# A change to a kernel

A Trainium2 kernel in Tile. Each change is traced through the code before it is run; then its result is given, and at the end why.

## The inputs

From the reference program:

~~~python
kernel_name = 'mk_adj_seq_d2_adj_512_3ed22e'
def setup_inputs(seed: int = 0):
    np.random.seed(seed)
    _w = jnp.asarray
    def _rec_inputs():
        import jax
        import jax.numpy as jnp
        _gk = jax.random.key(seed)
        x = 7.22e-05 + 1 * jax.random.normal(jax.random.fold_in(_gk, 1), (64, 256, 512), jnp.float32)
        _a = jax.random.bernoulli(jax.random.fold_in(_gk, 2), 0.03125, (64, 256, 256))
        _a = jnp.logical_or(_a, jnp.swapaxes(_a, -1, -2))
        _a = jnp.logical_or(_a, jnp.eye(256, dtype=bool))
        _af = _a.astype(jnp.float32)
        adj = _af
        return x, adj
    x, adj = _rec_inputs()
    def _L0_gnn_setup():
        import jax, jax.numpy as jnp
        import numpy as np
        BS, N, H = (8, 2048, 512)
        NEG_INF = -1000000000.0
        LEAKY_SLOPE = 0.01
        key = jax.random.key(seed)
        ks = jax.random.split(key, 8)
        feats = jax.random.normal(ks[0], (BS, N, H), dtype=jnp.float32)
        adj = jax.random.randint(ks[1], (BS, N, N), 0, 2).astype(jnp.float32)
        adj = jnp.maximum(adj, jnp.eye(N, dtype=jnp.float32)[None])
        s = 1.0 / np.sqrt(H)
        return {'feats': feats, 'adj_mat': adj, 'fc_w': jax.random.normal(ks[2], (H, H), dtype=jnp.float32) * s, 'fc_b': jax.random.normal(ks[3], (H,), dtype=jnp.float32) * s, 'q_w': jax.random.normal(ks[4], (1, H), dtype=jnp.float32) * s, 'q_b': jax.random.normal(ks[5], (1,), dtype=jnp.float32) * s, 'k_w': jax.random.normal(ks[6], (1, H), dtype=jnp.float32) * s, 'k_b': jax.random.normal(ks[7], (1,), dtype=jnp.float32) * s}
    _L0_gnn_all = _L0_gnn_setup()
    _L0_gnn_in = {k: v for k, v in _L0_gnn_all.items() if k in ('fc_w', 'fc_b', 'q_w', 'q_b', 'k_w', 'k_b', )}
    del _L0_gnn_all
    def _L1_gnn_setup():
        import jax, jax.numpy as jnp
        import numpy as np
        NUM_HEADS = 8
        EPS = 1e-09
        key = jax.random.key(seed)
        ks = jax.random.split(key, 8)
        B, N, D = (2, 2048, 512)
        s = 1.0 / np.sqrt(D)
        x = jax.random.normal(ks[0], (B, N, D), dtype=jnp.float32)
        adjacency = jax.random.uniform(ks[1], (B, N, N), dtype=jnp.float32)
        W_q = jax.random.normal(ks[2], (D, D), dtype=jnp.float32) * s
        W_k = jax.random.normal(ks[3], (D, D), dtype=jnp.float32) * s
        W_v = jax.random.normal(ks[4], (D, D), dtype=jnp.float32) * s
        b_q = jnp.zeros((D,), jnp.float32)
        b_k = jnp.zeros((D,), jnp.float32)
        b_v = jnp.zeros((D,), jnp.float32)
        w_g = jax.random.normal(ks[5], (2 * D,), dtype=jnp.float32) * (1.0 / np.sqrt(2 * D))
        b_g = jnp.zeros((), jnp.float32)
        return {'x': x, 'adjacency': adjacency, 'W_q': W_q, 'b_q': b_q, 'W_k': W_k, 'b_k': b_k, 'W_v': W_v, 'b_v': b_v, 'w_g': w_g, 'b_g': b_g}
    _L1_gnn_all = _L1_gnn_setup()
    _L1_gnn_in = {k: v for k, v in _L1_gnn_all.items() if k in ('W_q', 'b_q', 'W_k', 'b_k', 'W_v', 'b_v', 'w_g', 'b_g', )}
    del _L1_gnn_all
    return {
        "x": x,
        "adj": adj,
        "L0_gnn_fc_w": _L0_gnn_in["fc_w"],
        "L0_gnn_fc_b": _L0_gnn_in["fc_b"],
        "L0_gnn_q_w": _L0_gnn_in["q_w"],
        "L0_gnn_q_b": _L0_gnn_in["q_b"],
        "L0_gnn_k_w": _L0_gnn_in["k_w"],
        "L0_gnn_k_b": _L0_gnn_in["k_b"],
        "L1_gnn_W_q": _L1_gnn_in["W_q"],
        "L1_gnn_b_q": _L1_gnn_in["b_q"],
        "L1_gnn_W_k": _L1_gnn_in["W_k"],
        "L1_gnn_b_k": _L1_gnn_in["b_k"],
        "L1_gnn_W_v": _L1_gnn_in["W_v"],
        "L1_gnn_b_v": _L1_gnn_in["b_v"],
        "L1_gnn_w_g": _L1_gnn_in["w_g"],
        "L1_gnn_b_g": _L1_gnn_in["b_g"],
    }
~~~

## The kernel

This version passes the check below. Parts that the changes do not touch are left out, as marked.

~~~python
from contextlib import ExitStack
import concourse.bass as bass
import concourse.tile as tile
from concourse import act_sets
from concourse import mybir
from concourse.bass import ts
from concourse.masks import make_identity
from concourse._compat import with_exitstack
F32 = mybir.dt.float32
I32 = mybir.dt.int32
AF = mybir.ActivationFunctionType
ALU = mybir.AluOpType
AX = mybir.AxisListType
ENGINES = {getattr(mybir.EngineType, e) for e in ("PE", "DVE", "Activation", "Pool", "SP")}
P = 128
LOWEST = -3.4028234663852886e38
R_LOW, R_HIGH = 1e-20, 1e25
@with_exitstack
def kernel_body(
    ctx: ExitStack,
    tc: tile.TileContext,
    x: bass.AP,
# ... lines 23 to 38 left out
):
    nc = tc.nc
    NB, N, D = x.shape
    NH = 8
    HD = D // NH
    B = 32
    RS = P // 4
    NC = D // P
    TPG = N // P
    GP = 2
    T = GP * TPG
    TOK = GP * N
    NG = NB // GP
    SCALE = 1.0 / HD**0.5
    HALF = D // 2
# ... lines 54 to 56 left out
    const = ctx.enter_context(tc.tile_pool(name="const", bufs=1))
# ... lines 58 to 63 left out
    ident = const.tile([P, P], F32, tag="ident", name="ident")
    make_identity(nc, ident)
    eps = const.tile([P, 1], F32, tag="eps", name="eps")
    nc.gpsimd.memset(eps, 1e-9)
    minus = const.tile([P, 1], F32, tag="minus", name="minus")
    nc.gpsimd.memset(minus, -1.0)
    def column(src, tag, pool=const, q=nc.sync):
        t = pool.tile([P, NC], F32, tag=tag, name=tag)
        q.dma_start(t, src.rearrange("(c p) -> p c", p=P))
        return t
    def row(src, tag, pool=const):
        n = src.shape[0]
        t = pool.tile([P, n], F32, tag=tag, name=tag)
        nc.sync.dma_start(t, src.unsqueeze(0).to_broadcast([P, n]))
        return t
    def weights(src, tag, pool):
        t = pool.tile([P, NC, D], F32, tag=tag, name=tag)
        nc.sync.dma_start(t, src.rearrange("(c p) d -> p c d", p=P))
        return t
    def transposed_weights(w, pool, psum, copy):
        t = pool.tile([P, NC, D], F32, tag="fcT", name="fcT")
        for hc in range(NC):
            pt = psum.tile([P, 512], F32, tag="bank", name=f"pfc_{hc}")
            for oc in range(NC):
                nc.tensor.transpose(pt[:, ts(oc, P)], w[:, oc, ts(hc, P)], ident)
            copy(t[:, hc, :], pt)
        return t
    wk_row = const.tile([P, D], F32, tag="wk_row", name="wk_row")
    wq_row = const.tile([P, D], F32, tag="wq_row", name="wq_row")
    kqc = const.tile([P, 1], F32, tag="kqc", name="kqc")
    NR = 4
    recip0 = const.tile([P, NG, T], F32, tag="recip0", name="recip0")
    recip1 = const.tile([P, NR, GP, NC, N // B], F32, tag="recip1", name="recip1")
    def fast():
        main = ExitStack()
        with main:
            one = main.enter_context(tc.tile_pool(name="one", bufs=1))
            wts = main.enter_context(tc.tile_pool(name="wts", bufs=1))
            two = main.enter_context(tc.tile_pool(name="two", bufs=2))
            four = main.enter_context(tc.tile_pool(name="four", bufs=4))
            six = main.enter_context(tc.tile_pool(name="six", bufs=6))
            ps = main.enter_context(
                tc.tile_pool(name="ps", bufs=4, space=bass.MemoryType.PSUM)
            )
            psc = main.enter_context(
                tc.tile_pool(name="psc", bufs=2, space=bass.MemoryType.PSUM)
            )
            def bank(name):
                return ps.tile([P, 512], F32, tag="bank", name=name)
            def pair(name):
                return psc.tile([P, 2, 512], F32, tag="pair", name=name)
            dram = main.enter_context(
                tc.tile_pool(name="dram", bufs=2, space=bass.MemoryType.DRAM)
            )
            drams = main.enter_context(
                tc.tile_pool(name="drams", bufs=4, space=bass.MemoryType.DRAM)
            )
            def load_adj(g):
                a_sb = one.tile([P, TPG, GP * N // B, B], F32, tag="adj", name=f"adj_{g}")
                src = af[ts(g, TOK), :].rearrange(
                    "(b r) (j q c) -> q r j b c", r=B, q=P // B, c=B
                )
                for q in range(P // B):
                    nc.sync.dma_start(a_sb[q * B : (q + 1) * B], src[q])
                return a_sb
            def load_x(g):
                x_sb = one.tile([P, T, D], F32, tag="x", name=f"x_{g}")
                nc.sync.dma_start(x_sb, xf[ts(g, TOK), :].rearrange("(t p) d -> p t d", p=P))
                return x_sb
            ones = const.tile([P, 2, RS], F32, tag="ones", name="ones")
# ... lines 134 to 136 left out
            every = const.tile([P, P], F32, tag="every", name="every")
# ... lines 138 to 141 left out
            fc_nat = one.tile([P, T, D], F32, tag="xT", name="fc_nat")
            for c in range(NC):
                nc.scalar.dma_start(fc_nat[:, c, :], fc_w[ts(c, P), :])
            def rows_of_chunks(vectors, name, tag):
                t = one.tile([NC * len(vectors), P], F32, tag=tag, name=name)
                for n, v in enumerate(vectors):
                    nc.sync.dma_start(t[n * NC : (n + 1) * NC, :], v.rearrange("(c p) -> c p", p=P))
                return t
# ... lines 150 to 155 left out
            cols_0 = const.tile([P, 3 * NC], F32, tag="cols_0", name="cols_0")
            cols_1 = const.tile([P, 2 * NC], F32, tag="cols_1", name="cols_1")
            qw_col, kw_col, fcb_col = (cols_0[:, ts(n, NC)] for n in range(3))
            bq_col, bv_col = (cols_1[:, ts(n, NC)] for n in range(2))
            def columns(rows, cols, name):
                n = rows.shape[0]
                pt = bank(name)
                nc.tensor.transpose(pt[:, 0:n], rows, ident[0:n, 0:n])
                nc.vector.tensor_copy(cols, pt[:, 0:n])
# ... lines 165 to 168 left out
            def rows_of_x():
                pr = bank("rows_qk")[0:2, :]
                for oc in range(NC):
                    nc.tensor.matmul(
                        pr, lhsT=cols_0[:, oc : oc + NC + 1 : NC], rhs=fc_nat[:, oc, :],
                        start=(oc == 0), stop=(oc == NC - 1),
                    )
                rows = one.tile([2, D], F32, tag="junk", name="rows_qk_sb")
                nc.scalar.copy(rows, pr)
                return rows
            def spread_rows(rows):
                for n, dst in enumerate((wq_row, wk_row)):
                    pt = bank(f"row_{n}")
                    nc.tensor.matmul(
                        pt, lhsT=ident[0:2, n : n + 1].to_broadcast([2, P]), rhs=rows,
                        start=True, stop=True,
                    )
                    nc.scalar.copy(dst, pt)
            def constant():
                both = two.tile([P, NC], F32, tag="c", name="qk_col")
                part = two.tile([P, 2, T], F32, tag="kq", name="qk_fcb")
# ... lines 190 to 200 left out
            def constants_of_projections():
# ... lines 202 to 210 left out
                rows = two.tile([P, HALF], F32, tag="xt", name="pc_rows")
                nc.scalar.copy(rows, pc)
                def add():
                    pt = bank("pct")
                    for m in range(2):
                        nc.tensor.transpose(pt[:, ts(m, P)], rows[:, ts(m, P)], ident)
                    cols = pt[:, 0 : 2 * P].rearrange("p (m n r) -> p n m r", m=2, r=RS)
                    for n, col in enumerate((bq_col, bq_col, bv_col, bv_col)):
                        half = col[:, ts(n % 2, 2)]
                        nc.vector.tensor_tensor(half, half, cols[:, n, :, 0], ALU.add)
                    nc.vector.tensor_tensor(bv_col, bv_col, fcb_col, ALU.add)
                return add
            def block(w, r, c):
                return w[:, 2 * r : 2 * r + 2, c * HALF : (c + 1) * HALF]
            def blocks_of_weights(w, name):
                a11, a12, a21, a22 = (block(w, f, o) for o, f in ((0, 0), (0, 1), (1, 0), (1, 1)))
                s = wts.tile([P, 3, 2, HALF], F32, tag=f"{name}_s", name=f"{name}_s")
                a_w[name] = {1: a11, 2: a12, 3: s[:, 2], 4: a22, 5: a21, 6: s[:, 0], 7: s[:, 1]}
                return [
                    lambda: nc.vector.tensor_tensor(s[:, 1], a11, a21, ALU.subtract),
                    lambda: nc.vector.tensor_tensor(a21, a21, a22, ALU.add),
                    lambda: nc.vector.tensor_tensor(s[:, 0], a21, a11, ALU.subtract),
                    lambda: nc.vector.tensor_tensor(s[:, 2], a12, s[:, 0], ALU.subtract),
                ]
            def blocks_of_tokens(xT, name):
                b11, b12, b21, b22 = (block(xT, f, k) for f, k in ((0, 0), (0, 1), (1, 0), (1, 1)))
                s = one.tile([P, 4, 2, N], F32, tag="tb", name=name)
                sums = ((b12, b11), (b22, s[:, 0]), (b22, b12), (b21, s[:, 1]))
                def issue(n):
                    nc.vector.tensor_tensor(s[:, n], *sums[n], ALU.subtract)
                return {1: b11, 2: b21, 3: b22, 4: s[:, 3], 5: s[:, 0], 6: s[:, 1], 7: s[:, 2]}, issue
            def blocks_of_x1(xp, name):
                def by_pieces(b):
                    return b.rearrange("p (a n m) -> p a n m", a=P // B, m=B)
                def by_chunks(b):
                    return b.rearrange("p (t c n) -> p c t n", t=TPG, c=2)
                def place(b):
                    return b.rearrange("p (n a m) -> p a n m", a=P // B, m=B)
                b11, b12, b21, b22 = (xp[:, f, k] for f, k in ((0, 0), (0, 1), (1, 0), (1, 1)))
                s = one.tile([P, 4, TPG * HALF], F32, tag="tb", name=name)
# ... lines 251 to 253 left out
                xc = one.tile([P, 3, TPG * HALF], F32, tag="xT", name=f"{name}_c")
                def issue(n):
                    nc.vector.tensor_tensor(t[n], *sums[n], ALU.subtract)
                def copy(n):
                    nc.scalar.copy(place(xc[:, n]), (given[0], given[2], given[3])[n])
                def moving(b):
                    return b.rearrange("p (a t c m) -> p c t a m", a=P // B, t=TPG, m=B)
# ... lines 261 to 265 left out
            class Product:
                scores = False
                def __init__(self, name, a, b, out, rows, bias=None):
                    self.name, self.a, self.b, self.out = name, a, b, out
                    self.rows, self.bias = rows, bias
# ... lines 271 to 285 left out
                def fresh(self, n, scores=False):
                    name = f"{self.name}_{n}"
                    dst = (pair(name)[:, 0] if scores else bank(name)).rearrange(
                        "p (m k) -> p m k", m=2
                    )
                    self.add(n, dst, True)
                    return dst
                def read(self, dst, src, o):
                    if self.bias is None:
                        nc.scalar.copy(dst, src)
                        return
                    for m in range(2):
                        nc.scalar.activation(
                            dst[:, m], src[:, m], AF.Identity,
                            bias=self.bias[:, 2 * o + m : 2 * o + m + 1],
                        )
                def keep(self, src, o, n):
                    s = four.tile([P, 2, HALF], F32, tag="s", name=f"{self.name}_s{n}")
                    self.read(s, src, o)
                    return s
                def sum(self, o, k, src, s):
                    nc.vector.tensor_tensor(self.out(o, k), src, s, ALU.add)
                def p1(self):
                    self.r = self.fresh(1)
                def keep_1(self):
                    self.s1 = self.keep(self.r, 0, 1)
                def p2(self):
                    self.r1 = self.fresh(2)
                def sum_00(self):
                    self.sum(0, 0, self.r1, self.s1)
                def p6(self):
                    self.add(6, self.r, False)
                    self.s2 = self.keep(self.r, 1, 2)
                def p7(self):
                    self.r2 = self.fresh(7, self.scores)
                def p5(self):
                    self.add(5, self.r, False)
                    self.s4 = self.keep(self.r, 1, 4)
                def sum_11(self):
                    self.sum(1, 1, self.r2, self.s4)
                def p3(self):
                    self.add(3, self.r, False)
                    self.read(self.out(0, 1), self.r, 0)
                def p4(self):
                    self.add(4, self.r2, False)
                def sum_10(self):
                    self.sum(1, 0, self.r2, self.s2)
            class Mixed(Product):
                def __init__(self, name, a, b, out, r):
                    super().__init__(name, a, b, out, True)
                    self.recip = r
                def keep(self, src, o, n):
                    k = n // 4
                    s = four.tile([P, 2, HALF], F32, tag="s", name=f"{self.name}_s{n}")
                    for m in range(2):
                        nc.scalar.mul(s[:, m], src[:, m], self.recip[:, TPG * k + m : TPG * k + m + 1])
                    nc.gpsimd.tensor_tensor(s, s, self.out(o, k), ALU.add)
                    return s
                def sum(self, o, k, src, s):
                    dst = self.out(o, k)
                    for m in range(2):
                        nc.vector.scalar_tensor_tensor(
                            dst[:, m], src[:, m], self.recip[:, TPG * k + m : TPG * k + m + 1],
                            s[:, m], ALU.mult, ALU.add,
                        )
                def p3(self):
                    self.add(3, self.r, False)
                def sum_01(self):
                    self.sum(0, 1, self.r, self.out(0, 1))
            def dot_rows(src, w_row, init, dst, name):
                junk = one.tile([P, D], F32, tag="junk", name=name)
                nc.vector.tensor_tensor_reduce(
                    out=junk, in0=src, in1=w_row, scale=1.0, scalar=init,
                    op0=ALU.mult, op1=ALU.add, accum_out=dst,
                )
            v_all = one.tile([P, T, D], F32, tag="v", name="v")
            class Group:
                def __init__(self, g):
                    self.g = g
                    self.kq = two.tile([P, 2, T], F32, tag="kq", name=f"kq_{g}")
                def load_adj(self):
                    self.a = load_adj(self.g)
                def load_x(self):
                    self.x = load_x(self.g)
                def dot_k(self, t):
                    dot_rows(
                        self.x[:, t, :], wk_row, kqc, self.kq[:, 0, t : t + 1], f"jk_{self.g}_{t}"
                    )
                def dot_q(self, t):
                    dot_rows(
                        self.x[:, t, :], wq_row, 0.0, self.kq[:, 1, t : t + 1], f"jq_{self.g}_{t}"
                    )
                def adjt(self, mask=False):
                    g = self.g
                    self.am = two.tile([P, TPG, GP, N], F32, tag="am", name=f"am_{g}")
                    self.e0 = one.tile([P, TPG, GP, N], F32, tag="e0", name=f"e0_{g}")
                    flat = "p j g i -> p (j g i)"
                    am, e0 = self.am.rearrange(flat), self.e0.rearrange(flat)
                    nc.vector.transpose(am, self.a.rearrange("p j b c -> p (j b c)"))
                    if mask:
                        nc.vector.tensor_scalar(e0, am, 1.0, 1e9, ALU.subtract, ALU.mult)
                def mask(self):
                    flat = "p j g i -> p (j g i)"
                    am, e0 = self.am.rearrange(flat), self.e0.rearrange(flat)
                    nc.scalar.activation(e0, am, AF.Identity, bias=minus)
                    nc.scalar.mul(e0, e0, 1e9)
                def add_eps(self):
                    am = self.am.rearrange("p j g i -> p (j g i)")
                    nc.scalar.activation(am, am, AF.Identity, bias=eps)
                def queries(self):
                    pt = bank(f"qrow_{self.g}")
                    for t in range(T):
                        nc.tensor.transpose(
                            pt[:, ts(t, P)], self.kq[:, 1, t : t + 1].to_broadcast([P, P]),
                            ident,
                        )
                    self.qrow = one.tile([P, P, T], F32, tag="qrow", name=f"qrow_{self.g}")
                    nc.scalar.copy(self.qrow.rearrange("p n t -> p t n"), pt.rearrange("p (t n) -> p t n", t=T))
                def spread(self):
                    q = dram.tile([TOK], F32, tag="q", name=f"q_{self.g}")
                    nc.sync.dma_start(q.rearrange("(p t) -> p t", p=P), self.kq[:, 1, :])
                    self.qrow = one.tile([P, P, T], F32, tag="qrow", name=f"qrow_{self.g}")
                    nc.sync.dma_start(
                        self.qrow.rearrange("p n t -> p (n t)"),
                        q.unsqueeze(0).to_broadcast([P, TOK]),
                    )
                def weights(self, jc):
                    e = self.e0[:, jc].rearrange("p g i -> p (g i)")
                    for gr in range(GP):
                        t = gr * TPG + jc
                        eg = self.e0[:, jc, gr].rearrange("p (t n) -> p t n", t=TPG)
                        nc.vector.scalar_tensor_tensor(
                            eg, self.qrow[:, :, ts(gr, TPG)].rearrange("p n t -> p t n"),
                            self.kq[:, 0, t : t + 1], eg, ALU.add, ALU.add,
                        )
                    nc.vector.scalar_tensor_tensor(e, e, 0.01, e, ALU.mult, ALU.max)
                    nc.scalar.activation(e, e, AF.Exp)
                def add_tiles(self):
                    self.es0 = two.tile([P, TOK], F32, tag="xt", name=f"es0_{self.g}")
                    e0, es0 = self.e0, self.es0.rearrange("p (g i) -> p g i", g=GP)
                    nc.vector.tensor_tensor(es0, e0[:, 0], e0[:, 1], ALU.add)
                def parts_0(self):
                    turned = two.tile([P, TOK], F32, tag="xt", name=f"es0t_{self.g}")
                    self.part0 = one.tile([P, TOK // B], F32, tag="part0", name=f"part0_{self.g}")
                    nc.vector.transpose(turned, self.es0)
                    nc.vector.tensor_reduce(
                        self.part0, turned.rearrange("p (m c) -> p m c", c=B), AX.X, ALU.add
                    )
                def recip(self):
                    pt = bank(f"rc_{self.g}")[:, 0 : TOK // B]
                    nc.tensor.matmul(pt, lhsT=every, rhs=self.part0, start=True, stop=True)
                    tot = one.tile([P, T], F32, tag="tot0", name=f"tot0_{self.g}")
                    for q in range(P // B):
                        rows = slice(q * B, (q + 1) * B)
                        nc.scalar.copy(
                            tot[rows, :], pt[rows, :].rearrange("p (t q) -> p q t", q=P // B)[:, q]
                        )
                    nc.vector.reciprocal(recip0[:, self.g, :], tot)
                def sums(self):
                    sm = bank(f"sm0_{self.g}")[:, 0:P]
                    for jc in range(TPG):
                        for t in range(T):
                            gr, ic = divmod(t, TPG)
                            nc.tensor.matmul(
                                sm[ts(t, RS), :], lhsT=ones[:, 0, :], rhs=self.e0[:, jc, gr, ts(ic, P)],
                                start=(jc == 0), stop=(jc == TPG - 1), tile_position=(0, t * RS),
                            )
                    self.sms = one.tile([P, P], F32, tag="sms", name=f"sms_{self.g}")
                    nc.scalar.copy(self.sms, sm)
                def recip_of_sums(self):
                    pt = bank(f"rc_{self.g}")[:, 0:P]
                    nc.tensor.transpose(pt, self.sms, ident)
                    nc.vector.reciprocal(
                        recip0[:, self.g, :], pt.rearrange("p (t r) -> p t r", t=T)[:, :, 0]
                    )
                def mix(self, c):
                    g = self.g
                    if c == 0:
                        def of_tokens(src):
                            return lambda o, k: src[
                                :, TPG * k : TPG * (k + 1), o * HALF : (o + 1) * HALF
                            ]
                        self.yT = one.tile([P, NC, TOK], F32, tag="xT", name=f"yT_{g}")
                        b, self.ysum = blocks_of_tokens(self.yT, f"tb_{g}")
                        self.pf = Mixed(
                            f"pf_{g}", "fc", b, of_tokens(self.x), recip0[:, g, :]
                        )
                    y = bank(f"y_{g}_{c}")
                    for gr in range(GP):
                        for j in range(TPG):
                            nc.tensor.matmul(
                                y[:, ts(gr, N)], lhsT=self.x[:, gr * TPG + j, ts(c, P)],
                                rhs=self.e0[:, j, gr, :],
                                start=(gr == 0 and j == 0), stop=(gr == GP - 1 and j == TPG - 1),
                                skip_group_check=True,
                            )
                    nc.scalar.copy(self.yT[:, c, :], y)
                def features_first(self):
                    g = self.g
                    xT = one.tile([P, NC, TOK], F32, tag="qT", name=f"xT_{g}")
# ... lines 486 to 498 left out
                    def product(t):
                        pp = bank(f"fp_{g}_{t}")
                        for c in range(NC):
                            nc.tensor.matmul(
                                pp, lhsT=xT[:, c, ts(t, P)], rhs=fcT[:, c, :],
                                start=(c == 0), stop=(c == NC - 1),
                            )
                        nc.scalar.copy(fp[:, t, :], pp)
# ... lines 507 to 545 left out
                def begin(self):
                    g = self.g
                    def to(dst):
                        return lambda o, k: block(dst, o, k)
                    def to_v(o, k):
                        return self.v[:, TPG * k : TPG * (k + 1), o * HALF : (o + 1) * HALF]
                    self.d = {}
                    self.x1T = one.tile([P, 2, GP, TPG * HALF], F32, tag="x1T", name=f"x1T_{g}")
                    self.c = two.tile([P, T], F32, tag="c", name=f"c_{g}")
                    self.qT = one.tile([P, NC, TOK], F32, tag="qT", name=f"qT_{g}")
                    self.kT = one.tile([P, NC, TOK], F32, tag="kT", name=f"kT_{g}")
# ... lines 557 to 562 left out
                def send(self, o, k):
                    x1 = self.x[:, TPG * k : TPG * (k + 1), o * HALF : (o + 1) * HALF]
                    xt = two.tile([P, TPG * HALF], F32, tag="xt", name=f"xt_{self.g}_{o}{k}")
                    nc.vector.transpose(
                        xt.rearrange("p (q n m) -> p n q m", q=P // B, m=B), x1
                    )
                    d = drams.tile([P, TPG * HALF], F32, tag="x1", name=f"xd_{self.g}_{o}{k}")
                    nc.sync.dma_start(d, xt)
                    self.d[o, k] = d
                def fetch_by_act(self, o, k):
                    self.fetch(o, k, nc.scalar)
                def fetch_by_both(self, o, k):
                    self.fetch(o, k, two_queues=True)
                def fetch(self, o, k, queue=nc.sync, two_queues=False):
                    src = self.d[o, k].rearrange("(a r) (q n) -> q r a n", r=B, q=P // B)
                    dst = self.x1T[:, o, k].rearrange("(q r) (a n) -> q r a n", r=B, a=P // B)
                    for q in range(P // B):
                        (nc.scalar if two_queues and q % 2 else queue).dma_start(dst[q], src[q])
                def x1t(self, t):
                    pt = bank(f"x1Tp_{self.g}_{t}")
                    for c in range(NC):
                        nc.tensor.transpose(pt[:, ts(c, P)], self.x[:, t, ts(c, P)], ident)
                    for f in range(2):
                        x1T = self.x1T[:, f, t // TPG].rearrange(
                            "p (a t c m) -> p t c a m", a=P // B, t=TPG, m=B
                        )
                        nc.scalar.copy(
                            x1T[:, t % TPG],
                            pt[:, ts(f, HALF)].rearrange("p (c a m) -> p c a m", c=2, m=B),
                        )
                def keys(self, t):
                    dot_rows(
                        self.x[:, t, :], wgc_row, 0.0, self.c[:, t : t + 1], f"jc_{self.g}_{t}"
                    )
                def residual(self, gr):
                    self.xv = one.tile([P, NC, N], F32, tag="oTs", name=f"xv_{self.g}_{gr}")
                    for c in range(NC):
                        nc.scalar.activation(
                            self.xv[:, c].rearrange("p (t a m) -> p t a m", t=TPG, m=B),
                            self.x1T[:, c // 2, gr].rearrange(
                                "p (a t c m) -> p c t a m", a=P // B, t=TPG, m=B
                            )[:, c % 2],
                            AF.Identity,
                            bias=bv_col[:, c : c + 1],
                        )
                def turn_residual(self, gr):
                    if gr == 0:
                        self.xb = {}
                    self.xb[gr] = two.tile([P, NC * N], F32, tag="xb", name=f"xb_{self.g}_{gr}")
                    nc.vector.transpose(self.xb[gr], self.xv.rearrange("p c i -> p (c i)"))
                def scores(self, u):
# ... lines 614 to 616 left out
                    for jc in range(TPG):
                        t = gr * TPG + jc
                        sc = pair(f"sc_{g}_{u}_{jc}").rearrange("p a (b i) -> p a b i", b=2)
                        for pr in range(2):
                            for par in range(2):
                                rows = slice(par * HD, (par + 1) * HD)
                                nc.tensor.matmul(
                                    sc[:, par, pr, :],
                                    lhsT=self.kT[rows, 2 * hg + pr, ts(t, P)],
                                    rhs=self.qT[rows, 2 * hg + pr, ts(gr, N)],
                                    start=True,
                                    stop=True,
                                )
                        if g == NG - 1 and u == 3:
                            if jc == 0:
                                last = one.tile([P, 2, 2, 2, N], F32, tag="x", name="e_last")
                            e = last[:, jc]
                        else:
                            e = six.tile([P, 2, 2, N], F32, tag="e", name=f"e_{g}_{u}_{jc}")
                        nc.scalar.activation(e, sc, AF.Exp, bias=self.c[:, t : t + 1], scale=SCALE)
                        self.e[u, jc] = e
                def factor(self, u, jc):
                    ef = self.e[u, jc].rearrange("p a b i -> p (a b) i")
                    nc.vector.tensor_tensor(
                        ef, ef,
                        self.am[:, jc, u // 2, :].unsqueeze(1).to_broadcast([P, 4, N]), ALU.mult,
                    )
                def both(self, u):
                    self.esum[u] = two.tile([P, 2, 2, N], F32, tag="es", name=f"es_{self.g}_{u}")
                    nc.vector.tensor_tensor(self.esum[u], self.e[u, 0], self.e[u, 1], ALU.add)
                def attend(self, gr):
                    g = self.g
                    self.oTs[gr] = one.tile([P, 2, 512], F32, tag="oTs", name=f"oTs_{g}_{gr}")
                    for hg in range(2):
                        po = bank(f"oT_{g}_{gr}_{hg}")
                        oT = po.rearrange("p (r i) -> p r i", r=2)
                        for pr in range(2):
                            for jc in range(TPG):
                                for par in range(2):
                                    h = 4 * hg + 2 * pr + par
                                    nc.tensor.matmul(
                                        oT[par * HD : (par + 1) * HD, pr, :],
                                        lhsT=self.v[:, gr * TPG + jc, ts(h, HD)],
                                        rhs=self.e[2 * gr + hg, jc][:, par, pr, :],
                                        start=(jc == 0),
                                        stop=(jc == TPG - 1),
                                    )
                        nc.scalar.copy(self.oTs[gr][:, hg, :], po)
                def parts(self, u):
                    g, (gr, hg), nb = self.g, divmod(u, 2), NC * N // B
                    if hg == 0:
                        self.part = two.tile([P, 2, nb], F32, tag="part", name=f"part_{g}_{gr}")
                    pool, tag = ((two, "osb"), (one, "e0"), (one, "e0"), (one, "adj"))[u]
                    turned = pool.tile([P, NC * N], F32, tag=tag, name=f"est_{g}_{u}")
                    nc.vector.transpose(turned, self.esum[u].rearrange("p a b i -> p (a b i)"))
                    nc.vector.tensor_reduce(
                        self.part[:, hg, :], turned.rearrange("p (m c) -> p m c", c=B),
                        AX.X, ALU.add,
                    )
                def totals(self, gr, dst):
                    half = NC * N // B // 2
                    for par in range(2):
                        nc.tensor.matmul(
                            dst[par * HD : (par + 1) * HD, :].rearrange("p (a m) -> p a m", a=2),
                            lhsT=every[:, 0:HD], rhs=self.part[:, :, par * half : (par + 1) * half],
                            start=True, stop=True, skip_group_check=True,
                        )
                    self.tot = dst
                def totals_1(self):
                    self.totals(1, bank(f"tot_{self.g}_1")[:, 0 : NC * N // B])
                def totals_0(self):
                    self.totals(0, bank(f"tot_{self.g}_0")[:, 0 : NC * N // B])
                def ratios(self, gr):
                    self.rs = recip1[:, self.g % NR, gr]
                    nc.vector.reciprocal(self.rs.rearrange("p m b -> p (m b)"), self.tot)
                def sums_1(self, gr):
                    g = self.g
                    sm = bank(f"sm_{g}_{gr}")[:, 0:N]
                    for hg in range(2):
                        for n in range(4):
                            nc.tensor.matmul(
                                sm[ts(n, RS), :], lhsT=ones[:, hg, :],
                                rhs=self.esum[2 * gr + hg][:, n // 2, n % 2, :],
                                start=(hg == 0), stop=(hg == 1), tile_position=(0, n * RS),
                                skip_group_check=True,
                            )
                    self.sms1[gr] = two.tile([P, N], F32, tag="xt", name=f"sms1_{g}_{gr}")
                    nc.scalar.copy(self.sms1[gr], sm)
                def sums_of_e(self, gr):
                    g = self.g
                    sm = bank(f"sm_{g}_{gr}")[:, 0:N]
                    for hg in range(2):
                        for jc in range(TPG):
                            for n in range(4):
                                nc.tensor.matmul(
                                    sm[ts(n, RS), :], lhsT=ones[:, hg, :],
                                    rhs=self.e[2 * gr + hg, jc][:, n // 2, n % 2, :],
                                    start=(hg == 0 and jc == 0), stop=(hg == 1 and jc == TPG - 1),
                                    tile_position=(0, n * RS), skip_group_check=True,
                                )
                    self.sms1[gr] = two.tile([P, N], F32, tag="xt", name=f"sms1_{g}_{gr}")
                    nc.scalar.copy(self.sms1[gr], sm)
                def turn(self, gr):
                    g = self.g
                    self.osb[gr] = two.tile([P, NC * N], F32, tag="osb", name=f"osb_{g}_{gr}")
                    nc.vector.transpose(self.osb[gr], self.oTs[gr].rearrange("p a i -> p (a i)"))
                def ratios_r(self, gr):
                    g, nb = self.g, N // B
                    rc = two.tile([P, 2, nb], F32, tag="rc", name=f"rc_{g}_{gr}")
                    nc.vector.reciprocal(rc, self.st.rearrange("p (b c) -> p c b", c=B)[:, 0:2, :])
                    rs = recip1[:, g % NR, gr].rearrange("p (h n) b -> p h n b", h=2)
                    nc.vector.tensor_copy(rs, rc.unsqueeze(2).to_broadcast([P, 2, 2, nb]))
                    for q in range(4):
                        m = q ^ 1
                        nc.vector.tensor_copy(
                            rs[q * B : (q + 1) * B, :, m % 2, :], rc[m * B : (m + 1) * B]
                        )
                    self.rs = recip1[:, g % NR, gr]
                def divide(self, gr):
                    nb, rs = N // B, self.rs
                    blocks = self.osb[gr].rearrange("p (m c) -> p m c", c=B)
                    nc.vector.tensor_tensor(
                        blocks, blocks,
                        rs.rearrange("p m b -> p (m b)").unsqueeze(2).to_broadcast(
                            [P, NC * nb, B]
                        ), ALU.mult,
                    )
                def complete(self, gr):
                    nc.vector.tensor_tensor(self.osb[gr], self.osb[gr], self.xb[gr], ALU.add)
                def ratios_t(self, gr):
                    self.st = one.tile([P, N], F32, tag="sms1", name=f"st_{self.g}_{gr}")
                    nc.vector.transpose(self.st, self.sms1[gr])
                def finish(self, gr):
                    g, nb = self.g, N // B
                    self.osb[gr] = two.tile([P, NC * N], F32, tag="osb", name=f"osb_{g}_{gr}")
                    for hg in range(2):
# ... lines 753 to 755 left out
                        nc.vector.tensor_tensor(
                            blocks, blocks,
                            self.rs[:, ts(hg, 2)].rearrange("p n b -> p (n b)").unsqueeze(2).to_broadcast(
                                [P, 2 * nb, B]
                            ), ALU.mult,
                        )
                        nc.vector.tensor_tensor(o, o, self.xb[gr][:, ts(hg, 512)], ALU.add)
                    self.store(gr, 2 * (nc.sync, nc.scalar) if gr else 4 * (nc.sync,))
                def store(self, gr, queues=4 * (nc.sync,)):
                    dst = of[ts(self.g * GP + gr, N), :].rearrange(
                        "(b r) (n q c) -> q r n b c", r=B, q=P // B, c=B
                    )
                    src = self.osb[gr].rearrange("p (n b c) -> p n b c", n=NC, c=B)
                    for q in range(P // B):
                        queues[q].dma_start(dst[q], src[q * B : (q + 1) * B])
            def in_range(lo, hi, name):
                n0, n1 = (hi - lo) * T, (hi - lo) * GP * NC * N // B
                ok = one.tile([P, n0 + n1], F32, tag="junk", name=f"ok_{name}")
                for src, a, b in ((recip0[:, lo:hi].rearrange("p g t -> p (g t)"), 0, n0),
                                  (recip1[:, lo % NR : lo % NR + hi - lo].rearrange(
                                      "p g a h b -> p (g a h b)"), n0, n0 + n1)):
                    nc.vector.tensor_scalar(ok[:, a:b], src, R_LOW, None, ALU.is_ge)
                    nc.vector.scalar_tensor_tensor(
                        ok[:, a:b], src, R_HIGH, ok[:, a:b], ALU.is_le, ALU.mult
                    )
                okp = const.tile([P, 1], F32, tag=f"okp_{name}", name=f"okp_{name}")
                nc.vector.tensor_reduce(okp, ok, AX.X, ALU.min)
                if "all" in checked:
                    nc.vector.tensor_tensor(okp, okp, checked["all"], ALU.min)
                checked["all"] = okp
            def attention_and_layer_0(D, A, F, X, check):
                A("scores:0")
                D("attend:1 totals_1")
                F("add_tiles")
                A("scores:1 factor:0:0 factor:0:1 pv.sum_11 pv.p3 pv.p4")
                D("ratios:1 turn:1")
                F("parts_0")
                A("factor:1:0 factor:1:1 pv.sum_10 both:0 both:1")
                check()
                F("mix:0 mix:1 ysum:0 recip")
                D("divide:1 complete:1 store:1")
                A("residual:1")
                F("mix:2 mix:3 ysum:1 ysum:2 ysum:3")
                A("parts:0")
                F("pf.p1 pf.keep_1 pf.p2 pf.p6 pf.sum_00 begin send:0:0 fetch:0:0")
                A("turn_residual:1 parts:1")
                F("pf.p7 pf.p5")
                A("scores:2 attend:0 totals_0")
                F("pf.sum_11 send:1:1 fetch:1:1")
                A("factor:2:0 factor:2:1 turn:0")
                F("pf.p3 pf.sum_01 send:0:1 pq.p1 pq.keep_1 copy:0 fetch_by_both:0:1")
                A("ratios:0 both:2")
                F("pf.p4 pf.sum_10 send:1:0")
                A("scores:3")
                F("fetch:1:0")
                A("factor:3:0")
                F("pk.p1 pk.keep_1 pv.p1 pv.keep_1")
            def check_ranges():
                in_range(NG - NR // 2, NG, "last")
                pk = bank("pok")
                nc.tensor.transpose(pk[0:1, 0:P], checked["all"], ident)
                def flag_ready():
                    oks = one.tile([1, 2], F32, tag="oks", name="oks")
                    nc.vector.tensor_reduce(oks[:, 0:1], pk[0:1, 0:P], AX.X, ALU.min)
                    nc.vector.tensor_copy(flag, oks[:, 0:1])
                return flag_ready
            checked = {}
            def step(d, a, f, n, check):
                def of(group):
                    def issue(pieces):
                        for piece in pieces.split():
                            name, *args = piece.split(":")
                            if group is None:
                                continue
                            target = group
                            if "." in name:
                                part, name = name.split(".")
                                target = getattr(group, part)
                            getattr(target, name)(*map(int, args))
                    return issue
                D, A, F, X = of(d), of(a), of(f), of(n)
                X("load_adj")
                if a is not None:
                    attention_and_layer_0(D, A, F, X, check)
                else:
                    f.features_first()
                    F("pq.p1 pq.keep_1 copy:0 pk.p1 pk.keep_1 pv.p1 pv.keep_1")
                F("xsum:0 xsum:1 xsum:2 pq.p6 keys:2 keys:3 keys:0 keys:1")
                X("load_x")
                A("factor:3:1 both:3")
                F("pq.p7 pq.p2 pq.sum_00 xsum:3 pq.p5 pk.p6 pq.sum_11 pq.p3")
                A("divide:0")
                X("dot_q:0 dot_q:1 dot_q:2 dot_q:3 spread")
                F("pq.p4 pq.sum_10 copy:1 copy:2")
                A("complete:0 store:0 parts:2")
                if n is None:
                    A("parts:3")
                F("pk.p7 pk.p5 pk.sum_11 residual:0")
# ... lines 854 to 858 left out
                F("turn_residual:0")
                if n is None:
                    A("attend:1 totals_1 ratios:1 turn:1 divide:1 complete:1 store:1")
                    F("residual:1 turn_residual:1")
                    F("pv.p2 scores:0 pv.p6 pv.sum_00 factor:0:0 factor:0:1 scores:1 both:0 pv.p7")
                    F("factor:1:0 factor:1:1 both:1 scores:2 pv.p5 sums_1:0 scores:3 pv.sum_11")
                    F("ratios_t:0 ratios_r:0 factor:2:0 factor:2:1 pv.p3 pv.p4 factor:3:0 pv.sum_10")
                    F("factor:3:1 attend:0 finish:0 sums_of_e:1 attend:1")
                    F("ratios_t:1 ratios_r:1 finish:1")
                    check_ranges()()
# ... lines 869 to 888 left out
                    def check():
                        if d is not None and (d.g % NR == NR - 1 or d.g == NG - NR // 2 - 1):
                            in_range(d.g // NR * NR, d.g + 1, f"{d.g}")
                    step(d, a, f, n, check)
                    d, a, f = a, f, n
    def general(pool):
# ... lines 895 to 904 left out
        with tc.tile_pool(name="gwps", bufs=2, space=bass.MemoryType.PSUM) as wps:
            fcT = transposed_weights(fc_nat, pool, wps, nc.vector.tensor_copy)
        with tc.For_i(0, NG, 1) as g, ExitStack() as stack:
            one = stack.enter_context(tc.tile_pool(name="gone", bufs=1))
            ps = stack.enter_context(
                tc.tile_pool(name="gps", bufs=4, space=bass.MemoryType.PSUM)
            )
            def bank(name):
                return ps.tile([P, 512], F32, tag="gbank", name=name)
            def tile_of(shape, name):
                return one.tile([P, *shape], F32, tag=name, name=name)
# ... lines 916 to 920 left out
            def transposed(src, name):
                dst = tile_of([NC, TOK], name)
                for c in range(NC):
                    pt = bank(f"{name}p{c}")
                    for t in range(T):
                        nc.tensor.transpose(pt[:, ts(t, P)], src[:, t, ts(c, P)], ident)
                    nc.vector.tensor_copy(dst[:, c, :], pt)
                return dst
            def product(dst, lhsT, rhs):
                for c in range(NC):
                    nc.tensor.matmul(
                        dst, lhsT=lhsT(c), rhs=rhs(c), start=(c == 0), stop=(c == NC - 1)
                    )
            def dots(src, w_row, init, name):
                dst = tile_of([T], name)
                for t in range(T):
                    junk = tile_of([D], "gjunk")
                    nc.vector.tensor_tensor_reduce(
                        out=junk, in0=src[:, t, :], in1=w_row, scale=1.0, scalar=init,
                        op0=ALU.mult, op1=ALU.add, accum_out=dst[:, t : t + 1],
                    )
                return dst
            def as_row(col, name):
                pt = bank(f"{name}p")
                for t in range(T):
                    nc.tensor.transpose(
                        pt[:, ts(t, P)], col[:, t : t + 1].to_broadcast([P, P]), ident
                    )
                dst = tile_of([TOK], name)
                nc.vector.tensor_copy(dst, pt)
                return dst
            def softmax(e, sums):
                mx = tile_of([1], "gmx")
                nc.vector.tensor_reduce(mx, e, AX.X, ALU.max, negate=True)
                nc.scalar.activation(e, e, AF.Exp, bias=mx, accum_out=sums)
# ... lines 956 to 1051 left out
    flag = const.tile([1, 1], I32, tag="flag", name="flag")
# ... lines 1053 to 1055 left out
    with tc.If(fine == 0):
        with tc.tile_pool(name="gw", bufs=1) as pool:
            general(pool)
_INS = [
# ... lines 1060 to 1064 left out
_OUTS = [((64, 256, 512), "float32")]
def kernel(**inputs):
# ... lines 1067 to 1073 left out
    for name in _INS:
# ... lines 1075 to 1078 left out
        args.append(nc.dram_tensor(f"in_{name}_dram", a.shape, _mybir.dt.from_np(a.dtype), kind="ExternalInput").ap())
    for i, (shape, dtype) in enumerate(_OUTS):
        dt = _mybir.dt.from_np(_np.dtype(dtype))
        args.append(nc.dram_tensor(f"out_{i}_dram", shape, dt, kind="ExternalOutput").ap())
# ... lines 1083 to 1088 left out
~~~

## The check

Each version is built for the chip and then run in the instruction-level simulator with its race detector on. The run must end, and the outputs must be finite and agree with the reference within bounds. A version can fail by a data race, a semaphore race, a deadlock, NaN or inf, wrong values, a read of memory that it has not written, or a refusal by the build. The simulator fills memory that was never written with NaN and refuses most reads of bytes that still belong to an earlier tile. Tile gives a tile its slot at its first write; tiles of one tag take their slots in the order in which the code first writes them, while other ready work may be reordered; a deadlock over slots is found when the kernel is built.

## Change 1, to the kernel above

~~~diff
--- before.py
+++ after.py
@@ -359,7 +359,9 @@
                     op0=ALU.mult, op1=ALU.add, accum_out=dst,
                 )
             v_all = one.tile([P, T, D], F32, tag="v", name="v")
+            ALL = 2 * NC * N // B + TOK // B
             class Group:
+                older = None
                 def __init__(self, g):
                     self.g = g
                     self.kq = two.tile([P, 2, T], F32, tag="kq", name=f"kq_{g}")
@@ -426,14 +428,27 @@
                     nc.vector.tensor_tensor(es0, e0[:, 0], e0[:, 1], ALU.add)
                 def parts_0(self):
                     turned = two.tile([P, TOK], F32, tag="xt", name=f"es0t_{self.g}")
-                    self.part0 = one.tile([P, TOK // B], F32, tag="part0", name=f"part0_{self.g}")
+                    if self.older is None:
+                        self.parts_all = two.tile(
+                            [P, ALL], F32, tag="part", name=f"part0_{self.g}"
+                        )
+                    else:
+                        self.parts_all = self.older.part_all
                     nc.vector.transpose(turned, self.es0)
                     nc.vector.tensor_reduce(
-                        self.part0, turned.rearrange("p (m c) -> p m c", c=B), AX.X, ALU.add
+                        self.parts_all[:, ALL - TOK // B : ALL], turned.rearrange("p (m c) -> p m c", c=B), AX.X, ALU.add
                     )
                 def recip(self):
-                    pt = bank(f"rc_{self.g}")[:, 0 : TOK // B]
-                    nc.tensor.matmul(pt, lhsT=every, rhs=self.part0, start=True, stop=True)
+                    lo = ALL - TOK // B
+                    first = lo if self.older is None else 0
+                    all_sums = bank(f"rc_{self.g}")[:, 0:ALL]
+                    nc.tensor.matmul(
+                        all_sums[:, first:ALL], lhsT=every, rhs=self.parts_all[:, first:ALL],
+                        start=True, stop=True,
+                    )
+                    if self.older is not None:
+                        self.older.all_sums = all_sums[:, 0:lo]
+                    pt = all_sums[:, lo:ALL]
                     tot = one.tile([P, T], F32, tag="tot0", name=f"tot0_{self.g}")
                     for q in range(P // B):
                         rows = slice(q * B, (q + 1) * B)
@@ -665,7 +680,8 @@
                 def parts(self, u):
                     g, (gr, hg), nb = self.g, divmod(u, 2), NC * N // B
                     if hg == 0:
-                        self.part = two.tile([P, 2, nb], F32, tag="part", name=f"part_{g}_{gr}")
+                        self.part_all = two.tile([P, ALL], F32, tag="part", name=f"part_{g}_{gr}")
+                        self.part = self.part_all[:, 0 : 2 * nb].rearrange("p (a m) -> p a m", a=2)
                     pool, tag = ((two, "osb"), (one, "e0"), (one, "e0"), (one, "adj"))[u]
                     turned = pool.tile([P, NC * N], F32, tag=tag, name=f"est_{g}_{u}")
                     nc.vector.transpose(turned, self.esum[u].rearrange("p a b i -> p (a b i)"))
@@ -689,6 +705,14 @@
                 def ratios(self, gr):
                     self.rs = recip1[:, self.g % NR, gr]
                     nc.vector.reciprocal(self.rs.rearrange("p m b -> p (m b)"), self.tot)
+                def ratios_of_all(self):
+                    self.rs = recip1[:, self.g % NR, 1]
+                    sums = self.all_sums.rearrange("p (a b m) -> p b a m", a=2, b=2)
+                    for par in range(2):
+                        rows = slice(par * HD, (par + 1) * HD)
+                        nc.vector.reciprocal(
+                            self.rs[rows].rearrange("p (a n) b -> p a (n b)", a=2), sums[rows, par]
+                        )
                 def sums_1(self, gr):
                     g = self.g
                     sm = bank(f"sm_{g}_{gr}")[:, 0:N]
@@ -785,15 +809,15 @@
                 checked["all"] = okp
             def attention_and_layer_0(D, A, F, X, check):
                 A("scores:0")
-                D("attend:1 totals_1")
+                D("attend:1")
                 F("add_tiles")
                 A("scores:1 factor:0:0 factor:0:1 pv.sum_11 pv.p3 pv.p4")
-                D("ratios:1 turn:1")
+                D("turn:1")
                 F("parts_0")
                 A("factor:1:0 factor:1:1 pv.sum_10 both:0 both:1")
                 check()
                 F("mix:0 mix:1 ysum:0 recip")
-                D("divide:1 complete:1 store:1")
+                D("ratios_of_all divide:1 complete:1 store:1")
                 A("residual:1")
                 F("mix:2 mix:3 ysum:1 ysum:2 ysum:3")
                 A("parts:0")
@@ -834,6 +858,7 @@
                             getattr(target, name)(*map(int, args))
                     return issue
                 D, A, F, X = of(d), of(a), of(f), of(n)
+                f.older = d
                 X("load_adj")
                 if a is not None:
                     attention_and_layer_0(D, A, F, X, check)
~~~

### Trace

1. The hunks in diff order.
 (a) `ALL = 2 * NC * N // B + TOK // B`, and class attribute `older = None`.
 (b) `parts_0`: tag `part0` (pool `one`) goes. The layer-0 partial sums land in columns `ALL - TOK // B : ALL` of a tile of tag `part` (pool `two`), either a new one or the older group's `part_all`.
 (c) `recip`: one matmul covers columns `first:ALL` of one PSUM bank. `older.all_sums` keeps the left part.
 (d) `parts`: the tile widens to `[P, ALL]`, and `self.part` becomes a view of its first `2 * nb` columns.
 (e) New `ratios_of_all`: two VectorE reciprocals from PSUM into `recip1[:, g % NR, 1]`.
 (f) `attention_and_layer_0`: `totals_1` and `ratios:1` leave the D pieces, and `ratios_of_all` is put in front of `divide:1`, after `check()` and `recip`.
 (g) `step`: `f.older = d`.

2. Sizes. NC=4, N=256, B=32, D=512, P=128, GP=2, so TOK=512, nb=4*256/32=32 and TOK//B=16. ALL = 64+16 = 80 and `lo` = 64. In floats, `self.part` takes columns 0..63 and the layer-0 sums take 64..79. The two regions meet without overlap. An 80-column fp32 output is 320 bytes, inside a 2 KiB bank.

3. Who writes the moving operand `self.parts_all[:, first:ALL]`? With `older` None, `first` = 64 and only the 16 columns that `parts_0` wrote are read. With an older group d, `part_all` was last set by `parts(2)` of d, issued as `A("complete:0 store:0 parts:2")` one step earlier. Columns 32..63 come from `parts(3)`. When n is not None that call is not among the printed lines. The old `totals_1` at the start of the next step read the same columns, so they were complete before that point, and `recip` comes later still. Columns 64..79 come from `parts_0`, issued before `recip`. All bytes have a writer.

4. Can the two slots of tag `part` deadlock? In the first step with `a` set and d None, the first writes come in the order `part0_1` (slot 0), `part_0_0` (slot 1), `part_0_1` (slot 0 again). The third needs `recip` of group 1, which stands before `parts:0` in the code. In a middle step the older tile in slot 0 is read by `recip`. `part_g_0` takes slot 1, whose last reader was `totals_0` a step earlier, and `part_g_1` takes slot 0 after `recip`. No reader waits on a later allocation.

5. Do the sums land where the old ones did? The old `totals` put `part[:, :, par*16:(par+1)*16]` on partitions `par*64..par*64+63`, as (a m) with a=2, m=16. The new matmul gives all 64 columns on all 128 partitions. `"p (a b m) -> p b a m"` splits column a*32+b*16+m, and `sums[rows, par]` picks b=par. The destination `"p (a n) b -> p a (n b)"` has a=2 and (n b)=2*8=16. The shapes are [64, 2, 16] on both sides with the same element order. Each reciprocal has one PSUM input at partition 0 or 64 and an SBUF output at the same partitions. The Trainium skill's PSUM page allows a VectorE instruction one tensor input from PSUM.

6. Lifetime of the bank. `rc_g` is read by the four `scalar.copy` calls in `recip` and then by `ratios_of_all`, issued straight after `recip`. `mix:2` and `mix:3` come after that. With four banks, no later allocation has to precede this read. ScalarE and VectorE touch one bank here; both depend on the matmul, and Tile serializes accesses to one bank by two engines.

7. `f.older = d`: could f be None? The next statements call `F(...)` and, for `a` None, `f.features_first()`, so f is an object in every step. With n None, group f finishes through `sums_1`/`sums_of_e` and `ratios_r`, while a uses `totals_1 ratios:1` through `self.part`, still the right view.

8. What lies between the old place of `ratios:1` and the new one? In the old order, `D("ratios:1 turn:1")` preceded `check()`. Now `check()` comes first, then `F("mix:0 mix:1 ysum:0 recip")`, then `D("ratios_of_all ...")`. Does `check` read what `ratios:1` wrote?
 It is `if d is not None and (d.g % NR == NR - 1 or ...): in_range(d.g // NR * NR, d.g + 1, ...)`, and it runs in the step where d is the group whose `ratios:1` moved. `in_range` reads `recip1[:, lo % NR : lo % NR + hi - lo]`, all of `p g a h b`, so both values of gr.

9. By hand. NG = 64/2 = 32 and NR = 4. For d.g = 0, 1, 2 the condition is false. Their slots 0..2 at gr=1 are filled by `ratios_of_all` in their own steps, and gr=0 by `A("ratios:0 both:2")`.
 At d.g = 3 the condition 3 % 4 == 3 holds: `in_range(0, 4)`. Slots 0..2 are full and slot 3 gr=0 was written one step earlier. Slot 3 gr=1 is written by `ratios_of_all` of group 3, traced after this read in the same step. No earlier group has g % 4 == 3. `recip1` is one `const` tile, and no printed line fills it beforehand. Its 32 columns for [3, 1] have therefore never been written when `nc.vector.tensor_scalar(ok[:, a:b], src, R_LOW, None, ALU.is_ge)` reads them.

10. Could reordering rescue the read? Tile orders accesses by the order traced: here the read comes first and the write second, a write-after-read dependency. The later reciprocal must wait for the check, so the read meets unwritten bytes on every schedule.
 At d.g = 7 the same columns hold group 3's values, which are stale but finite. At d.g = 29, slot 1 gr=1 holds group 25's.

11. What follows at d.g = 3? The unwritten bytes are NaN in the simulator. How the compares treat NaN, and whether the flag would then select `general`, matters less than the read itself, which touches never-written memory in the fast path before any output check.

12. Weighing. Steps 2 to 7 close: layout, slots, bank lifetime and the moved sums all hold. Step 9 is certain on every schedule: the range check for groups 0..3 reads group 3's `recip1` ratios for gr=1 before anything has written them. The forecast is a read of unwritten memory, with NaN on the way as the nearest other name for it.

Verdict before the run: it reads memory that it has not written, or goes out of bounds (chance of passing: 6 in 100).

### Result

The version read memory that it had not written, or went out of bounds.

~~~text
RuntimeError: Attempt to read data for sbuf tensor recip1_72 (id: 13) accessed memory that's partially uninitialized
~~~

## Trying a fix

Step 9 found this fault. The message's `recip1_72` is the `recip1` tile, and "partially uninitialized" fits its one missing block, `[:, 3, 1]`, read by `in_range`. The repair must put `check()` after `ratios_of_all`; restoring `ratios:1` would undo the merged sums.

~~~diff
--- before.py
+++ after.py
@@ -816,7 +816,7 @@
                 F("parts_0")
                 A("factor:1:0 factor:1:1 pv.sum_10 both:0 both:1")
-                check()
                 F("mix:0 mix:1 ysum:0 recip")
                 D("ratios_of_all divide:1 complete:1 store:1")
+                check()
                 A("residual:1")
                 F("mix:2 mix:3 ysum:1 ysum:2 ysum:3")
~~~

At `d.g` = 3 all four slots of `recip1` are written before `in_range` reads them, and at 7 or 29 the read sees the current group. Group 4 overwrites slot 0 only at `ratios:0`, issued later. The tile of tag `junk` is first written a little later, with no other user of that tag between, so no slot cycle is expected. What remains is a wrong value or race in the merged sums that the first fault hid. Chance of passing: 91 in 100.

The patched version passed the check.

The pass confirms that the early read is gone; the patched version was not run on a chip. Moving `check()` cures the fault and keeps the merged sums, giving up only the check's earlier place in the order. The forecast says "Group 4 overwrites slot 0 only at `ratios:0`"; that holds for gr 0, while `ratios_of_all` overwrites gr 1 one step later, also after the check. The printed lines show no other place to mend.

## Why change 1 failed

The rule, for most reads of a tile, this VectorE one included, is that all bytes of the read must have been written by accesses traced before it, because Tile keeps the traced order of a read and a write of the same bytes. Earlier writes to other blocks of the tile do not help. It rests on the code's order and the run. Before the change, `D("ratios:1 turn:1")` stood ahead of `check()`.

On a chip (not run) the first check would judge leftover SBUF bytes in one block, and later full checks would judge that block's values of four groups earlier. The gr 1 ratios of groups 27 and 29 would never be checked. The division itself uses the right values, so harm to the output depends on those bytes and on `general`, which is partly left out.

The trace in hindsight. Step 9 decided it, with step 8 finding the changed order. One reason in step 7 is unsound: `F(...)` skips a group that is None, so those calls do not show that f is an object in every step. The pass of the patched version, which keeps `f.older = d`, shows it. Recounted, ALL = 80, NG = 32, the 32 columns per slot and gr, and group 25 in slot 1 at `d.g` = 29 all hold.

Step 9's claim that nothing fills `recip1` beforehand covered printed lines only; the failing run settles it. Step 4's first trip assumed that the left-out part of `features_first` makes no `parts_0` tile. The patched version keeps the bank, slot and layout changes of steps 2 to 7, so its pass closes those doubts for the simulator only. The trace named no second fault, and the runs showed none.

To carry over. When a write to a tile is moved later in the issue order, or a read of it earlier, list every read of the written bytes that now stands before the write, and go through conditional reads by hand at the first trip on which they run.
